# Reordering the TensorE and VectorE end-of-phase schedules of the first layer

A Trainium2 kernel in raw Bass, reviewed for correctness before it was run.

## The reference

~~~python
import numpy as np
import jax
import jax.numpy as jnp
def _softmax(x, axis=-1):
    return jax.nn.softmax(x, axis=axis)
def _gelu(x):
    return jax.nn.gelu(x, approximate=True)
def _silu(x):
    return jax.nn.silu(x)
def _sigmoid(x):
    return jax.nn.sigmoid(x)
def _layernorm(x, axis=-1, eps=1e-05):
    m = jnp.mean(x, axis=axis, keepdims=True)
    v = jnp.var(x, axis=axis, keepdims=True)
    return (x - m) / jnp.sqrt(v + eps)
def _scatter_add(tgt, idx, src, axis=0):
    return tgt.at[idx].add(src)
def _segment_sum(src, seg, n):
    return jax.ops.segment_sum(src, seg, n)
kernel_name = 'mk_xattn_ffn_d2_seqx_r4_3944a2'
def setup_inputs(seed: int=0):
    np.random.seed(seed)
    _w = jnp.asarray
    def _rec_inputs():
        import jax
        import jax.numpy as jnp
        _rk = jax.random.key(seed)
        x = -0.0003929 + 0.9999 * jax.random.normal(jax.random.fold_in(_rk, 1), (64, 128, 256), jnp.float32)
        _lenS = 128 - jax.random.randint(jax.random.fold_in(_rk, 7), (64,), 0, max(1, 128 // 4) + 1, jnp.int32)
        _lenS2 = 128 - jax.random.randint(jax.random.fold_in(_rk, 8), (64,), 0, max(1, 128 // 4) + 1, jnp.int32)
        _ctx_768P = jax.random.normal(jax.random.fold_in(_rk, 11), (64, 16, 192), jnp.float32)
        _ctx_768c = jax.random.dirichlet(jax.random.fold_in(_rk, 511), 0.3 * jnp.ones((16,), jnp.float32), (64, 128))
        _ctx_768t = jnp.einsum('bsk,bkd->bsd', _ctx_768c, _ctx_768P)
        _ctx_768t = _ctx_768t * jax.lax.rsqrt(jnp.mean(jnp.square(_ctx_768t)) + 1e-12) * 0.953939
        ctx_768 = 0.00095986 + 0.999812 * (_ctx_768t + 0.3 * jax.random.normal(jax.random.fold_in(_rk, 611), (64, 128, 192), jnp.float32))
        _validS = jnp.arange(128)[None, :] < _lenS[:, None]
        _validS2 = jnp.arange(128)[None, :] < _lenS2[:, None]
        _causal = jnp.tril(jnp.ones((128, 128), dtype=bool))
        mask_BxS2_bf1 = jnp.ones((64, 128), dtype=bool)
        return (x, ctx_768, mask_BxS2_bf1)
    x, ctx_768, mask_BxS2_bf1 = _rec_inputs()
    def _L0_xattn_setup():
        import jax, jax.numpy as jnp
        import numpy as np
        DIM = 256
        CTX_DIM = 192
        HEADS = 16
        key = jax.random.key(seed)
        ks = jax.random.split(key, 7)
        B, N, M = (4, 1024, 64)
        x = jax.random.normal(ks[0], (B, N, DIM), dtype=jnp.float32)
        context = jax.random.normal(ks[1], (B, M, CTX_DIM), dtype=jnp.float32)
        context_mask = jnp.ones((B, M), dtype=bool)
        s_d = 1.0 / np.sqrt(DIM)
        s_c = 1.0 / np.sqrt(CTX_DIM)
        Wq = jax.random.normal(ks[2], (DIM, DIM), dtype=jnp.float32) * s_d
        Wk = jax.random.normal(ks[3], (CTX_DIM, DIM), dtype=jnp.float32) * s_c
        Wv = jax.random.normal(ks[4], (CTX_DIM, DIM), dtype=jnp.float32) * s_c
        Wo = jax.random.normal(ks[5], (DIM, DIM), dtype=jnp.float32) * s_d
        return {'x': x, 'context': context, 'context_mask': context_mask, 'Wq': Wq, 'Wk': Wk, 'Wv': Wv, 'Wo': Wo}
    _L0_xattn_all = _L0_xattn_setup()
    _L0_xattn_in = {k: v for k, v in _L0_xattn_all.items() if k in ('Wq', 'Wk', 'Wv', 'Wo')}
    del _L0_xattn_all
    def _L0_ffn_setup():
        import jax, jax.numpy as jnp
        import numpy as np
        D_MODEL = 256
        EXPERT_DIM = 1024
        N_EXPERTS = 8
        CAP_FACTOR = 0.5
        key = jax.random.key(seed)
        ks = jax.random.split(key, 7)
        inp = {'input': jax.random.normal(ks[0], (4, 1024, D_MODEL), dtype=jnp.float32), 'w_switch': jax.random.normal(ks[1], (D_MODEL, N_EXPERTS), dtype=jnp.float32) * 0.02, 'b_switch': jnp.zeros((N_EXPERTS,), jnp.float32), 'w1': jax.random.normal(ks[2], (N_EXPERTS, D_MODEL, EXPERT_DIM), dtype=jnp.float32) * 0.02, 'b1': jnp.zeros((N_EXPERTS, EXPERT_DIM), jnp.float32), 'w2': jax.random.normal(ks[3], (N_EXPERTS, EXPERT_DIM, D_MODEL), dtype=jnp.float32) * 0.02, 'b2': jnp.zeros((N_EXPERTS, D_MODEL), jnp.float32)}
        return inp
    _L0_ffn_all = _L0_ffn_setup()
    _L0_ffn_in = {k: v for k, v in _L0_ffn_all.items() if k in ('w_switch', 'b_switch', 'w1', 'b1', 'w2', 'b2')}
    del _L0_ffn_all
    def _L1_xattn_setup():
        import jax, jax.numpy as jnp
        import numpy as np
        IMAGE_DIM = 256
        TEXT_DIM = 192
        NUM_HEADS = 16
        HEAD_DIM = IMAGE_DIM // NUM_HEADS
        key = jax.random.key(seed)
        ks = jax.random.split(key, 14)
        B, N, M = (4, 1024, 128)
        s_img = 1.0 / np.sqrt(IMAGE_DIM)
        s_txt = 1.0 / np.sqrt(TEXT_DIM)
        s_ff = 1.0 / np.sqrt(2 * IMAGE_DIM)
        return {'x': jax.random.normal(ks[0], (B, N, IMAGE_DIM), jnp.float32), 'y': jax.random.normal(ks[1], (B, M, TEXT_DIM), jnp.float32), 'Wq': jax.random.normal(ks[2], (IMAGE_DIM, IMAGE_DIM), jnp.float32) * s_img, 'bq': jax.random.normal(ks[3], (IMAGE_DIM,), jnp.float32) * s_img, 'Wk': jax.random.normal(ks[4], (TEXT_DIM, IMAGE_DIM), jnp.float32) * s_txt, 'bk': jax.random.normal(ks[5], (IMAGE_DIM,), jnp.float32) * s_txt, 'Wv': jax.random.normal(ks[6], (TEXT_DIM, IMAGE_DIM), jnp.float32) * s_txt, 'bv': jax.random.normal(ks[7], (IMAGE_DIM,), jnp.float32) * s_txt, 'W1': jax.random.normal(ks[8], (IMAGE_DIM, 2 * IMAGE_DIM), jnp.float32) * s_img, 'b1': jax.random.normal(ks[9], (2 * IMAGE_DIM,), jnp.float32) * s_img, 'W2': jax.random.normal(ks[10], (2 * IMAGE_DIM, IMAGE_DIM), jnp.float32) * s_ff, 'b2': jax.random.normal(ks[11], (IMAGE_DIM,), jnp.float32) * s_ff}
    _L1_xattn_all = _L1_xattn_setup()
    _L1_xattn_in = {k: v for k, v in _L1_xattn_all.items() if k in ('Wq', 'bq', 'Wk', 'bk', 'Wv', 'bv', 'W1', 'b1', 'W2', 'b2')}
    del _L1_xattn_all
    def _L1_ffn_setup():
        import jax, jax.numpy as jnp
        import numpy as np
        NUM_NOD = 6
        MAX_PREV = 5
        NUM_EDGE = 20
        D = 256
        H = 8
        LN_EPS = 1e-06
        def _layernorm(x, g, b):
            mu = jnp.mean(x, axis=-1, keepdims=True)
            var = jnp.mean(jnp.square(x - mu), axis=-1, keepdims=True)
            return (x - mu) * jax.lax.rsqrt(var + LN_EPS) * g + b
        def _mha(q, k, v, wq, wk, wv, wo):
            B, S, d = q.shape
            dh = d // H
            qh = (q @ wq).reshape(B, S, H, dh)
            kh = (k @ wk).reshape(B, S, H, dh)
            vh = (v @ wv).reshape(B, S, H, dh)
            scores = jnp.einsum('bqhd,bkhd->bhqk', qh, kh) / jnp.sqrt(jnp.asarray(dh, q.dtype))
            attn = jax.nn.softmax(scores, axis=-1)
            ctx = jnp.einsum('bhqk,bkhd->bqhd', attn, vh).reshape(B, S, d)
            return ctx @ wo
        key = jax.random.key(seed)
        ks = jax.random.split(key, 12)
        B, S = (8, 256)
        scale = 1.0 / np.sqrt(D)
        return {'inputs': jax.random.normal(ks[0], (B, S, D), jnp.float32), 'ew': jax.random.uniform(ks[1], (NUM_NOD, 3), jnp.float32), 'act_w': jax.random.uniform(ks[2], (NUM_NOD,), jnp.float32), 'We': jax.random.normal(ks[3], (NUM_EDGE, D, D), jnp.float32) * scale, 'be': jnp.zeros((NUM_EDGE, D), jnp.float32), 'Wq': jax.random.normal(ks[4], (NUM_NOD, D, D), jnp.float32) * scale, 'Wk': jax.random.normal(ks[5], (NUM_NOD, D, D), jnp.float32) * scale, 'Wv': jax.random.normal(ks[6], (NUM_NOD, D, D), jnp.float32) * scale, 'Wo': jax.random.normal(ks[7], (NUM_NOD, D, D), jnp.float32) * scale, 'ln_g': jnp.ones((D,), jnp.float32), 'ln_b': jnp.zeros((D,), jnp.float32)}
    _L1_ffn_all = _L1_ffn_setup()
    _L1_ffn_in = {k: v for k, v in _L1_ffn_all.items() if k in ('ew', 'act_w', 'We', 'be', 'Wq', 'Wk', 'Wv', 'Wo', 'ln_g', 'ln_b')}
    del _L1_ffn_all
    return {'x': x, 'ctx_768': ctx_768, 'mask_BxS2_bf1': mask_BxS2_bf1, 'L0_xattn_Wq': _L0_xattn_in['Wq'], 'L0_xattn_Wk': _L0_xattn_in['Wk'], 'L0_xattn_Wv': _L0_xattn_in['Wv'], 'L0_xattn_Wo': _L0_xattn_in['Wo'], 'L0_ffn_w_switch': _L0_ffn_in['w_switch'], 'L0_ffn_b_switch': _L0_ffn_in['b_switch'], 'L0_ffn_w1': _L0_ffn_in['w1'], 'L0_ffn_b1': _L0_ffn_in['b1'], 'L0_ffn_w2': _L0_ffn_in['w2'], 'L0_ffn_b2': _L0_ffn_in['b2'], 'L1_xattn_Wq': _L1_xattn_in['Wq'], 'L1_xattn_bq': _L1_xattn_in['bq'], 'L1_xattn_Wk': _L1_xattn_in['Wk'], 'L1_xattn_bk': _L1_xattn_in['bk'], 'L1_xattn_Wv': _L1_xattn_in['Wv'], 'L1_xattn_bv': _L1_xattn_in['bv'], 'L1_xattn_W1': _L1_xattn_in['W1'], 'L1_xattn_b1': _L1_xattn_in['b1'], 'L1_xattn_W2': _L1_xattn_in['W2'], 'L1_xattn_b2': _L1_xattn_in['b2'], 'L1_ffn_ew': _L1_ffn_in['ew'], 'L1_ffn_act_w': _L1_ffn_in['act_w'], 'L1_ffn_We': _L1_ffn_in['We'], 'L1_ffn_be': _L1_ffn_in['be'], 'L1_ffn_Wq': _L1_ffn_in['Wq'], 'L1_ffn_Wk': _L1_ffn_in['Wk'], 'L1_ffn_Wv': _L1_ffn_in['Wv'], 'L1_ffn_Wo': _L1_ffn_in['Wo'], 'L1_ffn_ln_g': _L1_ffn_in['ln_g'], 'L1_ffn_ln_b': _L1_ffn_in['ln_b']}
def reference(x, ctx_768, mask_BxS2_bf1, L0_xattn_Wq, L0_xattn_Wk, L0_xattn_Wv, L0_xattn_Wo, L0_ffn_w_switch, L0_ffn_b_switch, L0_ffn_w1, L0_ffn_b1, L0_ffn_w2, L0_ffn_b2, L1_xattn_Wq, L1_xattn_bq, L1_xattn_Wk, L1_xattn_bk, L1_xattn_Wv, L1_xattn_bv, L1_xattn_W1, L1_xattn_b1, L1_xattn_W2, L1_xattn_b2, L1_ffn_ew, L1_ffn_act_w, L1_ffn_We, L1_ffn_be, L1_ffn_Wq, L1_ffn_Wk, L1_ffn_Wv, L1_ffn_Wo, L1_ffn_ln_g, L1_ffn_ln_b):
    import jax
    import jax.numpy as jnp
    def _L0_xattn_ref(x, context, context_mask, Wq, Wk, Wv, Wo):
        import jax, jax.numpy as jnp
        import numpy as np
        DIM = 256
        CTX_DIM = 192
        HEADS = 16
        B, N, _ = x.shape
        M = context.shape[1]
        hd = DIM // HEADS
        scale = hd ** (-0.5)
        q = (x @ Wq).reshape(B, N, HEADS, hd).transpose(0, 2, 1, 3)
        k = (context @ Wk).reshape(B, M, HEADS, hd).transpose(0, 2, 1, 3)
        v = (context @ Wv).reshape(B, M, HEADS, hd).transpose(0, 2, 1, 3)
        scores = jnp.einsum('bhid,bhjd->bhij', q, k) * scale
        max_neg = -jnp.finfo(scores.dtype).max
        scores = jnp.where(context_mask[:, None, None, :], scores, max_neg)
        attn = jax.nn.softmax(scores, axis=-1)
        out = jnp.einsum('bhij,bhjd->bhid', attn, v)
        out = out.transpose(0, 2, 1, 3).reshape(B, N, DIM)
        return out @ Wo
    def _L0_ffn_ref(input, w_switch, b_switch, w1, b1, w2, b2):
        import jax, jax.numpy as jnp
        import numpy as np
        D_MODEL = 256
        EXPERT_DIM = 1024
        N_EXPERTS = 8
        CAP_FACTOR = 0.5
        B, S, D = input.shape
        T = B * S
        E = b_switch.shape[0]
        capacity = int(CAP_FACTOR * T / E)
        x = input.reshape(T, D)
        logits = x @ w_switch + b_switch
        probs = jax.nn.softmax(logits, axis=-1)
        pmax = probs.max(axis=-1)
        routes = probs.argmax(axis=-1)
        oh = (routes[:, None] == jnp.arange(E)[None, :]).astype(jnp.int32)
        pos = (jnp.cumsum(oh, axis=0) * oh).sum(-1) - 1
        keep = pos < capacity
        slot = jnp.where(keep, routes * capacity + pos, E * capacity)
        buf = jnp.zeros((E * capacity + 1, D), x.dtype).at[slot].set(x)
        buf_e = buf[:E * capacity].reshape(E, capacity, D)
        h = jax.nn.relu(jnp.einsum('ecd,edh->ech', buf_e, w1) + b1[:, None, :])
        y = jnp.einsum('ech,ehd->ecd', h, w2) + b2[:, None, :]
        y_flat = jnp.concatenate([y.reshape(E * capacity, D), jnp.zeros((1, D), x.dtype)], axis=0)
        out = jnp.where(keep[:, None], y_flat[slot], x)
        scale = pmax / jax.lax.stop_gradient(pmax)
        out = out * scale[:, None]
        return out.reshape(B, S, D)
    def _L1_xattn_ref(x, y, Wq, bq, Wk, bk, Wv, bv, W1, b1, W2, b2):
        import jax, jax.numpy as jnp
        import numpy as np
        IMAGE_DIM = 256
        TEXT_DIM = 192
        NUM_HEADS = 16
        HEAD_DIM = IMAGE_DIM // NUM_HEADS
        B, N, _ = x.shape
        M = y.shape[1]
        q = (x @ Wq + bq).reshape(B, N, NUM_HEADS, HEAD_DIM)
        k = (y @ Wk + bk).reshape(B, M, NUM_HEADS, HEAD_DIM)
        v = (y @ Wv + bv).reshape(B, M, NUM_HEADS, HEAD_DIM)
        scale = 1.0 / np.sqrt(HEAD_DIM)
        scores = jnp.einsum('bnhd,bmhd->bhnm', q, k) * scale
        attn = jax.nn.softmax(scores, axis=-1)
        out = jnp.einsum('bhnm,bmhd->bnhd', attn, v).reshape(B, N, IMAGE_DIM)
        h = jax.nn.relu(out @ W1 + b1)
        return h @ W2 + b2
    def _L1_ffn_ref(inputs, ew, act_w, We, be, Wq, Wk, Wv, Wo, ln_g, ln_b):
        import jax, jax.numpy as jnp
        import numpy as np
        NUM_NOD = 6
        MAX_PREV = 5
        NUM_EDGE = 20
        D = 256
        H = 8
        LN_EPS = 1e-06
        def _layernorm(x, g, b):
            mu = jnp.mean(x, axis=-1, keepdims=True)
            var = jnp.mean(jnp.square(x - mu), axis=-1, keepdims=True)
            return (x - mu) * jax.lax.rsqrt(var + LN_EPS) * g + b
        def _mha(q, k, v, wq, wk, wv, wo):
            B, S, d = q.shape
            dh = d // H
            qh = (q @ wq).reshape(B, S, H, dh)
            kh = (k @ wk).reshape(B, S, H, dh)
            vh = (v @ wv).reshape(B, S, H, dh)
            scores = jnp.einsum('bqhd,bkhd->bhqk', qh, kh) / jnp.sqrt(jnp.asarray(dh, q.dtype))
            attn = jax.nn.softmax(scores, axis=-1)
            ctx = jnp.einsum('bhqk,bkhd->bqhd', attn, vh).reshape(B, S, d)
            return ctx @ wo
        nodes = {-1: inputs}
        lind = 0
        for c in range(NUM_NOD):
            nsrc = min(c + 1, MAX_PREV)
            snode = c - nsrc
            eq, ek, ev = (lind + nsrc - 1, lind, lind + nsrc // 2)
            in_q, in_k, in_v = (c - 1, snode, snode + nsrc // 2)
            q = ew[c, 0] * (nodes[in_q] @ We[eq] + be[eq])
            k = ew[c, 1] * (nodes[in_k] @ We[ek] + be[ek])
            v = ew[c, 2] * (nodes[in_v] @ We[ev] + be[ev])
            o = _mha(q, k, v, Wq[c], Wk[c], Wv[c], Wo[c])
            nodes[c] = act_w[c] * o + q
            lind += nsrc
        out = nodes[NUM_NOD - 1]
        return _layernorm(out, ln_g, ln_b)
    x = x + _L0_xattn_ref(_layernorm(x, axis=-1), ctx_768, mask_BxS2_bf1, L0_xattn_Wq, L0_xattn_Wk, L0_xattn_Wv, L0_xattn_Wo)
    x = x + _L0_ffn_ref(_layernorm(x, axis=-1), L0_ffn_w_switch, L0_ffn_b_switch, L0_ffn_w1, L0_ffn_b1, L0_ffn_w2, L0_ffn_b2)
    x = x + _L1_xattn_ref(_layernorm(x, axis=-1), ctx_768, L1_xattn_Wq, L1_xattn_bq, L1_xattn_Wk, L1_xattn_bk, L1_xattn_Wv, L1_xattn_bv, L1_xattn_W1, L1_xattn_b1, L1_xattn_W2, L1_xattn_b2)
    x = x + _L1_ffn_ref(_layernorm(x, axis=-1), L1_ffn_ew, L1_ffn_act_w, L1_ffn_We, L1_ffn_be, L1_ffn_Wq, L1_ffn_Wk, L1_ffn_Wv, L1_ffn_Wo, L1_ffn_ln_g, L1_ffn_ln_b)
    return x
_drawn_inputs = setup_inputs
def setup_inputs(seed=0):
    import zlib
    import numpy as np
    out = dict(_drawn_inputs(seed))
    spreads = {'L0_ffn_b_switch': (0.0, 0.1),
     'L0_ffn_b1': (0.0, 0.5),
     'L0_ffn_b2': (0.0, 0.1),
     'L1_ffn_be': (0.0, 0.1),
     'L1_ffn_ln_g': (1.0, 0.2),
     'L1_ffn_ln_b': (0.0, 0.1)}
    factors = {'L1_xattn_bq': 8.0,
     'L1_xattn_bk': 200.0,
     'L1_xattn_b1': 2.702,
     'L1_ffn_Wq': 200.0,
     'L1_ffn_Wk': 200.0}
    for name, (base, spread) in spreads.items():
        noise = np.random.default_rng([zlib.crc32(name.encode()), seed]).standard_normal(out[name].shape)
        drawn = base * np.exp(spread * noise) if base else spread * noise
        out[name] = jnp.asarray(drawn.astype(out[name].dtype))
    for name, factor in factors.items():
        out[name] = (out[name] * factor).astype(out[name].dtype)
    return out
~~~

## The kernel before

This version failed with a data race:

~~~text
RaceCondition: Single-core race (core 0)
READ(a_xn1T) without proper synchronization with prior op WRITE(a_xn1T) which is DVE instruction #1287, but this READ is only synchronized with DVE instructions through #1286.
Prior Instruction I-5976 : DVE TensorCopy wait:S[a_product_made]>=262 out=[dt.float32@a_xn1T_set:[[512, 128], [1, 512]]] in=[dt.float32@a_product1_set:[[512, 128], [1, 512]]]  update:S[a_product_used]++1
Current Instruction I-12198 :  PE Matmult wait:S[a_product_used]>=260 out=[dt.float32@a_product3_set:[[512, 128], [1, 8]]] in=[dt.float32@a_wsw_set:[[16, 128], [1, 8]], dt.float32@a_xn1T_set:[[512, 128], [1, 128]]] start_tensor_calc=True stop_tensor_calc=False tile_size=(128, 128) tile_position=(0, 0) 
~~~

Parts that the change does not touch are left out, as marked.

~~~python
from contextlib import ExitStack
import numpy as np
import concourse.bass as bass
from concourse import mybir
F32 = mybir.dt.float32
BF16 = mybir.dt.bfloat16
U8 = mybir.dt.uint8
U32 = mybir.dt.uint32
ALU = mybir.AluOpType
ACT = mybir.ActivationFunctionType
AX = mybir.AxisListType
P = 128
PAIR = 2
ROWS = 4
NEG = 2.0 ** 127
class Tally:
    def __init__(self, turn=0, per=0, base=0):
        self.past, self.n = turn * per + base, 0
    def up(self, k=1):
        self.n += k
        return self.past + self.n
    def now(self):
        return self.past + self.n
def consts_array():
    i = np.arange(P)
    parts = [np.eye(P), i[:, None] <= i[None, :], np.ones((P, P)),
             (i % 32 < 16)[:, None], (i % 32 >= 16)[:, None],
             np.broadcast_to(np.arange(8), (P, 8)), np.full((P, 2), -0.5),
             np.full((P, 2), 1e-5), np.full((P, 2), 1e-6)]
    return np.concatenate([np.asarray(a, np.float32) for a in parts], 1)
C_ID, C_TRI, C_ONE, C_EVEN, C_ODD, C_IOTA, C_HALF, C_EPS5, C_EPS6, C_END = \
    0, 128, 256, 384, 385, 386, 394, 396, 398, 400
BANKS = 4
NODES, MAX_PREV, CELL_HEADS = 6, 5, 8
KINDS = 5
FUSED_FIRST = 6
TO_Q, TO_K, TO_V, EDGE, OUT = range(KINDS)
def rows_of(ap, j):
    return ap.rearrange("(g b) t d -> g t b d", b=PAIR)[j]
def half_rows(a):
    return a.rearrange("(c p) n -> p c n", p=P)
def fuse_load(eng, io, fused, n, early):
    c, k, edge = fused[n]
    r = n % len(early["late"])
    weT, we = early["late"][r]
    eng.dma_start(weT, half_rows(io["edgesT"][edge])).then_inc(early["late_in"][r], 16)
    eng.dma_start(we, half_rows(io[("L1_ffn_Wq", "L1_ffn_Wk", "L1_ffn_Wv")[k]][c])).then_inc(early["late_in"][r], 16)
def cell_plan():
    plan, at = [], 0
    for c in range(NODES):
        n = min(c + 1, MAX_PREV)
        plan.append(dict(edge=(at + n - 1, at, at + n // 2), src=(c - 1, c - n, c - n + n // 2)))
        at += n
    return plan
def fused_weights(plan):
    return [(c, k, plan[c]["edge"][k]) for c in range(NODES) for k in (TO_Q, TO_K, TO_V)]
def unfold(table, jobs):
    order = [(t.rpartition(":")[0], int(t.rpartition(":")[2])) for t in table.split()]
    first, last = min(s for _, s in order), max(s for _, s in order)
    return [(name, k - s) for k in range(min(first, 0), jobs + last) for name, s in order if 0 <= k - s < jobs]
def ended(table, order, jobs):
    tail = [(t.rpartition(":")[0], jobs - int(t.rpartition(":")[2])) for t in table.split()]
    return [x for x in order if x not in tail] + tail
def headed(table, order):
    head = [(t.rpartition(":")[0], int(t.rpartition(":")[2])) for t in table.split()]
    return head + [x for x in order if x not in head]
def counted(order, test):
    n, at = 0, {}
    for name, j in order:
        if test(name):
            n += 1
            at[name, j] = n
    return at
FIRST_PE_ORDER = """
K:1 T0.1:3 S1:2 Tx:1 A:3 r.n:6 Q:1 O:3 T1.0:2 T0.0:2 S0:1 V:1 L:5 Tn:4 T1.1:2
"""
FIRST_DVE_ORDER = """
r.oh:5 S0.i0:1 K^:0 S0.i1:1 S1.x0:1 Tx^:0 S1.x1:1 S1.x3:1 S1.i0:1 A^:2 r.n^:5 S1.x2:1 S1.i1:1 Q^:0 S1.i3:1
O^:2 S0.i3:1 S1.i2:1 st1:2 S0.i2:1 S0.x0:0 S0.x1:0 S0.x3:0 V^:0 L^:4 r.sh:4 mk:-1 st:-1 S0.x2:0 Tn^:3
"""
FIRST_ACT_ORDER = """
S1.e1:1 S1.e3:1 S1.e2:1 T1^0:1 T1^1:1 T0^0:1 T0^1:1 S0.e0:0 S0.e1:0 S0.e3:0 r.ex:4 T1^2:1 S0.e2:0 T1^3:1
T0^3:1 T0^2:1 S1.e0:0
"""
FIRST_POOL_ORDER = """
rs:1 nm:1 rs1:4 S0.n0:2 nm1:4 S0.n1:2 S1.n0:2 S1.n1:2 S1.n3:2 S1.n2:2 S0.n3:2 S0.n2:2 put:9
"""
FIRST_PE_TAIL = """
A:1 O:1 L:3 Tn:2 F0:1 Tn:1 r.n:3 L:2 B0:1 L:1 F1:1 B1:1 r.n:1 F2:1 B2:1 F3:1 B3:1 F4:1 B4:1 F5:1 B5:1
"""
FIRST_DVE_TAIL = """
A^:1 O^:1 st1:1 L^:3 r.sh:3 Tn^:2 F0^:1 r.oh:3 Tn^:1 r.n^:3 L^:2 B0^:1 L^:1 r.sh:1 r.oh:1 F1^:1 B1^:1 r.n^:1
gate:1 F2^:1 B2^:1 F3^:1 B3^:1 F4^:1 B4^:1 F5^:1 B5^:1
"""
CAP_FACTOR = 0.5
OUT_OF_BOUNDS = 65536.0
def phase_first_layer(nc, io, scratch, keep, cst, consts_in, cell, first):
    x, ctx, mask, buf = io["x"], io["ctx_pairsT"], io["mask_BxS2_bf1"], scratch["buf"]
    B, T, D = x.shape
    E = io["L0_ffn_w_switch"].shape[1]
    CAP = int(CAP_FACTOR * B * T / E)
    JOBS = B // PAIR
    W2 = PAIR * T
    X_RING, ROW_RING, GROUP = 4, 6, 4
    MASK_JOBS, SENDS, RING = 4, 3, 3
    plan = cell_plan()
    fused = fused_weights(plan)
    SCALE = 1.0 / np.sqrt(D // CELL_HEADS)
    PAIRS_OF_HEADS = D // 32
    ends = sorted({*range(GROUP - 1, JOBS, GROUP), JOBS - 3, JOBS - 1})
    group_at = {j: k for k, j in enumerate(ends)}
    group_of = [sum(e < j for e in ends) for j in range(JOBS)]
    tiles_of = [(PAIR * (ends[k - 1] + 1 if k else 0), PAIR * (ends[k] + 1)) for k in range(len(ends))]
    def routed(order):
        return [(n, j) for n, j in order if not n.startswith("r.") or j in group_at]
    def masked(order):
        return [(n, j) for n, j in order if (n != "mk" or j % MASK_JOBS == 0)]
    on_pe, on_dve, on_act, on_pool = (masked(routed(unfold(t, JOBS))) for t in
                                      (FIRST_PE_ORDER, FIRST_DVE_ORDER, FIRST_ACT_ORDER, FIRST_POOL_ORDER))
    on_pe, on_dve = ended(FIRST_PE_TAIL, on_pe, JOBS), ended(FIRST_DVE_TAIL, on_dve, JOBS)
    def is_turn(n):
        return n[0] == "T" and n[1] in "01"
    def is_round(n):
        return n[0] == "S"
    def slots(n):
        return range(2 * int(n[-1]), 2 * int(n[-1]) + 2)
    n_prod = counted(on_pe, lambda n: not is_turn(n) and not is_round(n))
    n_turn = counted([(f"{n[:-2]}^{r}", j) for n, j in on_pe if is_turn(n) for r in slots(n)], lambda n: True)
    n_score = counted([(f"{n}.{r}", j) for n, j in on_pe if is_round(n) for r in range(ROWS)], lambda n: True)
    n_max = counted(on_dve, lambda n: is_round(n) and n[-2] == "x")
    n_inv = counted(on_dve, lambda n: is_round(n) and n[-2] == "i")
    n_used = counted(on_dve, lambda n: n[-1] == "^")
    n_exp = counted(on_act, lambda n: is_round(n))
    n_pT = counted(on_act, is_turn)
    n_norm = counted(on_pool, is_round)
    bank_of, filled_by = {}, []
    for n, j in on_pe:
        if is_turn(n):
            for r in slots(n):
                bank_of[f"{n[:-2]}^{r}", j] = len(filled_by)
                filled_by.append((f"{n[:-2]}^{r}", j))
        elif not is_round(n):
            bank_of[n + "^", j] = len(filled_by)
            filled_by.append((n + "^", j))
    rounds = [(n, j) for n, j in on_pe if is_round(n)]
    round_before = dict(zip(rounds[1:], rounds))
    def rows(ap, j):
        return ap.rearrange("(g b) t d -> g t b d", b=PAIR)[j]
    with ExitStack() as es:
        def sb(name, shape, dt=F32):
            return es.enter_context(nc.sbuf_tensor("a_" + name, [P] + shape, dt))
        def sem(name):
            return es.enter_context(nc.semaphore("a_" + name))
        wq, wk, wv, wo = (sb(n, [2, D]) for n in ("wq", "wk", "wv", "wo"))
        wsw, bsw = sb("wsw", [2, E]), sb("b_switch", [E])
        xt = sb("x", [X_RING, PAIR, D])
        xn, xT = sb("xn", [PAIR, D]), sb("xT", [2, W2])
        ct = sb("ctxT", [2, 2, W2])
        mku, mkb = sb("mask_u8", [2, MASK_JOBS * W2], U8), sb("mask_add", [2, MASK_JOBS * W2], BF16)
        one_row = sb("one_row", [P], BF16)
        stats, mv = sb("stats", [2, PAIR, 6]), sb("mean_var", [2, 2, PAIR, 2])
        veps, rstd = sb("var_eps", [2, 2, PAIR]), sb("rstd", [2, 2, PAIR])
        qT = sb("qT", [2, 2, W2])
        kE, kO = first["kT_even"], sb("kT_odd", [2, 2, W2])
        va = sb("v_even_odd", [2, PAIR, PAIRS_OF_HEADS, 4, 16])
        pr, pT = sb("probs", [2, PAIR, ROWS, 4, T]), sb("probsT", [PAIR, ROWS, 4, T])
        nmax, rsum, rinv = (sb(n, [2, PAIR, ROWS, 4]) for n in ("neg_max", "row_sum", "row_inv"))
        oT, xn1T = sb("oT", [2, W2]), sb("xn1T", [2, W2])
        xn1 = sb("xn1", [ROW_RING, PAIR, D])
        i8, before = sb("iota_less_E", [E]), sb("tokens_before", [B + 1, E])
        lg = sb("logits", [2 * PAIR * GROUP, E])
        weT, we = sb("edgeT", [RING, 2, D]), sb("edge_w", [RING, 2, D])
        zero = weT[:, 0].rearrange("p c n -> p (c n)")
        ew, aw, be, row5, fw, fb = (cell[n] for n in ("ew", "aw", "be", "row5", "w", "b"))
        e, pb, oh, at = (sb(n, [PAIR * GROUP, E]) for n in ("exp", "gate_probs", "one_hot", "place"))
        mx, pm = sb("mx", [PAIR * GROUP]), sb("pm", [B])
        route, pos, kept = (sb(n, [PAIR * GROUP]) for n in ("route", "pos", "kept"))
        S = [es.enter_context(nc.psum_tensor(f"a_scores{r}", [P, 4, T], F32)) for r in range(ROWS)]
        M = [es.enter_context(nc.psum_tensor(f"a_product{r}", [P, 4, T], F32)) for r in range(BANKS)]
        wq_in, wk_in, wv_in, wo_in, wsw_in, bsw_in = (sem(f"{n}_in") for n in ("wq", "wk", "wv", "wo", "wsw", "b_switch"))
        m_in = [sem(f"mask_in{p}") for p in range(2)]
        v_zeroed, ones_made, mask_made = sem("v_zeroed"), sem("ones_made"), sem("mask_made")
        small_in = sem("small_in")
        job_in = [sem(f"fuse_in{r}") for r in range(RING)]
        w1_in = sem("expert_w1_in")
        x_in, x1_out = ([sem(f"{n}{p}") for p in range(X_RING)] for n in ("x_in", "x1_out"))
        c_in, xn1_out = ([sem(f"{n}{p}") for p in range(2)] for n in ("ctx_in", "xn1_out"))
        sent = [sem(f"sent{p}") for p in range(SENDS)]
        prod, prod_used = sem("product_made"), sem("product_used")
        sco, max_made, exp_made, inv_made, norm_made = \
            sem("scores_made"), sem("max_made"), sem("exp_made"), sem("inv_made"), sem("norm_made")
        turned, pT_made = sem("turned_made"), sem("pT_made")
        xn_made, x1_made, xn1_made = sem("xn_made"), sem("x1_made"), sem("xn1_made")
        stat, var_made, veps_made, rstd_made = \
            ([sem(f"{n}{i}") for i in range(2)] for n in ("stats_made", "var_made", "veps_made", "rstd_made"))
        zero_made, buf_zeroed = sem("zero_made"), sem("buf_zeroed")
        step, shifted, exped, hot, slots_made = \
            sem("vector_step"), sem("shifted"), sem("exped"), sem("one_hot"), sem("slots_made")
        def bank(n, j):
            return M[bank_of[n, j] % BANKS]
        def head_strip(n):
            return int(n[1]), int(n[-1])
        block = es.enter_context(nc.Block())
        def halves(a):
            return a.rearrange("(c p) n -> p c n", p=P)
        @block.sync
        def _(sp):
            def fuse_load(n):
                c, k, edge = fused[n]
                sp.dma_start(weT[:, n % RING], halves(io["edgesT"][edge])).then_inc(job_in[n % RING], 16)
                sp.dma_start(we[:, n % RING], halves(io[("L1_ffn_Wq", "L1_ffn_Wk", "L1_ffn_Wv")[k]][c])).then_inc(job_in[n % RING], 16)
            def load(j):
                if j >= X_RING:
                    sp.wait_ge(xn1_made, j - X_RING + 1)
                    sp.wait_ge(x1_out[j % X_RING], 16 * (j // X_RING))
                sp.dma_start(xt[:, j % X_RING], rows(x, j)).then_inc(x_in[j % X_RING], 16)
                if j >= 2:
                    sp.wait_ge(prod, max(n_prod["K", j - 2], n_prod["V", j - 2]))
                sp.dma_start(ct[:, j % 2], halves(ctx[j])).then_inc(c_in[j % 2], 16)
            def store(j):
                sp.wait_ge(x1_made, j + 1)
                sp.dma_start(rows(scratch["x1"], j), xt[:, j % X_RING]).then_inc(x1_out[j % X_RING], 16)
                sp.wait_ge(xn1_made, j + 1)
                if j >= 2:
                    sp.wait_ge(xn1_out[j % 2], 16 * (j // 2))
                sp.dma_start(rows(scratch["xn1"], j), xn1[:, j % ROW_RING]).then_inc(xn1_out[j % 2], 16)
            def mask_rows(g):
                sp.dma_start(mku[:, g % 2], mask[2 * MASK_JOBS * g:2 * MASK_JOBS * (g + 1)].rearrange("b t -> (b t)")
                             .partition_broadcast(P)).then_inc(m_in[g % 2], 16)
            load(0)
            sp.dma_start(wv[:], halves(io["L0_xattn_Wv_rows"])).then_inc(wv_in, 16)
            sp.dma_start(wo[:], halves(io["L0_xattn_Wo"])).then_inc(wo_in, 16)
            load(1)
            sp.wait_ge(zero_made, 1)
            parts = buf.rearrange("(n p r) d -> n p (r d)", p=P, r=512 // D)
            for n in range(parts.shape[0]):
                sp.dma_start(parts[n], zero).then_inc(buf_zeroed, 16)
            mask_rows(1)
            for j in range(2, JOBS):
                load(j)
                if j % MASK_JOBS == 0 and j + MASK_JOBS < JOBS:
                    sp.wait_ge(mask_made, j // MASK_JOBS)
                    mask_rows(j // MASK_JOBS + 1)
                if j == 4:
                    sp.dma_start(ew[:], io["L1_ffn_ew"].rearrange("c k -> (c k)").partition_broadcast(P)
                                 .rearrange("p (c k) -> p c k", k=3)).then_inc(small_in, 16)
                    sp.dma_start(aw[:], io["L1_ffn_act_w"].partition_broadcast(P)).then_inc(small_in, 16)
                    sp.dma_start(be[:], io["be_cols"]).then_inc(small_in, 16)
                    sp.dma_start(row5[:], io["L1_ffn_be"][plan[-1]["edge"][0]].partition_broadcast(P)).then_inc(small_in, 16)
                if j == 12:
                    sp.wait_ge(buf_zeroed, 16 * parts.shape[0])
                    for n in range(RING):
                        fuse_load(n)
                if j == 16:
                    sp.dma_start(first["w1"], halves(io["L0_ffn_w1"][0])).then_inc(w1_in, 16)
                if j >= X_RING - 1:
                    store(j - X_RING + 1)
            for j in range(JOBS - X_RING + 1, JOBS - 1):
                store(j)
            for n in range(RING, FUSED_FIRST):
                sp.wait_ge(prod, n_prod[f"B{n - RING}", JOBS - 1])
                fuse_load(n)
            store(JOBS - 1)
            for p in range(SENDS):
                sp.wait_ge(sent[p], 16 * PAIR * len(range(p, JOBS, SENDS)))
            sp.dma_start(first["rows"], halves(buf[0:CAP])).then_inc(first["rows_in"], 16)
            sp.wait_ge(w1_in, 16)
            for p in range(X_RING):
                sp.wait_ge(x1_out[p], 16 * (JOBS // X_RING))
            for p in range(2):
                sp.wait_ge(xn1_out[p], 16 * (JOBS // 2))
        @block.gpsimd
        def _(pool):
            def rsqrt(i, j):
                pool.wait_ge(var_made[i], j + 1)
                nc.gpsimd.tensor_tensor(veps[:, i, j % 2], mv[:, i, j % 2, :, 1], cst[:, C_EPS5:C_EPS5 + 2], ALU.add).then_inc(veps_made[i], 1)
                pool.wait_ge(veps_made[i], j + 1)
                nc.gpsimd.tensor_tensor(rstd[:, i, j % 2], veps[:, i, j % 2], cst[:, C_HALF:C_HALF + 2], ALU.pow).then_inc(rstd_made[i], 1)
            def normal(src, dst, i, j, made):
                pool.wait_ge(rstd_made[i], j + 1)
                for b in range(PAIR):
                    k = nc.gpsimd.tensor_scalar(dst[:, b], src[:, b], mv[:, i, j % 2, b, 0:1], rstd[:, i, j % 2, b:b + 1],
                                                ALU.subtract, ALU.mult)
                k.then_inc(made, 1)
            last_slot = pool.to_reg(E * CAP - 1)
            nc.gpsimd.memset(zero, 0.0).then_inc(zero_made, 1)
            nc.gpsimd.memset(va[:], 0.0).then_inc(v_zeroed, 1)
            pool.wait_ge(consts_in, 16)
            for n, j in on_pool:
                if is_round(n):
                    b, r = head_strip(n)
                    pool.wait_ge(inv_made, n_inv[f"S{b}.i{r}", j])
# ... lines 293 to 352 left out
        def _(dve):
            V = nc.vector
# ... lines 355 to 380 left out
            for n, j in on_dve:
# ... lines 382 to 412 left out
                elif n == "O^":
                    V.tensor_tensor(xt[:, s], product(n, j), xt[:, s], ALU.add).then_inc(prod_used, 1)
                    dve.wait_ge(prod_used, n_used[n, j])
                    dve.sem_inc(x1_made, 1)
                elif n == "st1":
                    dve.wait_ge(x1_made, j + 1)
                    statistics(xt[:, s], 1, j)
                elif n == "Tn^":
                    V.tensor_copy(xn1T[:], product(n, j)).then_inc(prod_used, 1)
                elif n[0] == "F":
# ... lines 423 to 440 left out
                elif n[0:2] == "r.":
# ... lines 442 to 446 left out
                    def over_t(a):
                        return a.unsqueeze(1).broadcast_to([P, w, E])
                    if n == "r.sh":
                        dve.wait_ge(prod_used, n_used["L^", j])
                        l0 = t0 % (2 * PAIR * GROUP)
                        chain(V.tensor_reduce(mx[:, 0:w], lg[:, l0:l0 + w], AX.X, ALU.max))
                        V.tensor_tensor(pb[:, 0:w], lg[:, l0:l0 + w], over_e(mx), ALU.subtract).then_inc(shifted, 1)
                    elif n == "r.oh":
                        dve.wait_ge(exped, g + 1)
                        chain(V.tensor_reduce(mx[:, 0:w], e[:, 0:w], AX.X, ALU.add))
                        chain(V.reciprocal(mx[:, 0:w], mx[:, 0:w]))
                        chain(V.tensor_tensor(pb[:, 0:w], e[:, 0:w], over_e(mx), ALU.mult))
                        chain(V.tensor_reduce(pm[:, t0:t1], pb[:, 0:w], AX.X, ALU.max))
                        chain(V.tensor_tensor(oh[:, 0:w], pb[:, 0:w], over_e(pm[:, t0:t1]), ALU.is_equal))
                        chain(V.tensor_tensor(at[:, 0:w], oh[:, 0:w], over_t(i8[:]), ALU.mult))
                        chain(V.tensor_reduce(route[:, 0:w], at[:, 0:w], AX.X, ALU.min))
                        chain(V.tensor_tensor(oh[:, 0:w], over_t(i8[:]), over_e(route), ALU.is_equal))
                        for t in range(w):
                            k = V.tensor_tensor(before[:, t0 + t + 1], before[:, t0 + t], oh[:, t], ALU.add)
                            if t < w - 1:
                                chain(k)
                        k.then_inc(hot, 1)
                    else:
                        m = product(n, j).rearrange("p u w -> p (u w)")
                        V.tensor_tensor(at[:, 0:w], m[:, 0:w * E].rearrange("p (t e) -> p t e", e=E), oh[:, 0:w],
                                        ALU.mult).then_inc(prod_used, 1)
                        dve.wait_ge(prod_used, n_used[n, j])
# ... lines 474 to 481 left out
        def _(pe):
            ident = cst[:, C_ID:C_ID + P]
            T_ = nc.tensor
# ... lines 485 to 515 left out
            for n, j in on_pe:
# ... lines 517 to 559 left out
                elif n == "Tx":
                    pe.wait_ge(xn_made, j + 1)
                    turn_rows(product(n, j), xn).then_inc(prod, 1)
                elif n == "Tn":
                    pe.wait_ge(xn1_made, j + 1)
                    turn_rows(product(n, j), xn1[:, j % ROW_RING]).then_inc(prod, 1)
# ... lines 566 to 581 left out
                elif n == "L":
                    landed("Tn", j)
                    pe.wait_ge(wsw_in, 16)
                    project_rows(product(n, j), wsw, xn1T).then_inc(prod, 1)
                elif n == "r.n":
# ... lines 587 to 589 left out
                    pe.wait_ge(hot, g + 1)
                    T_.matmul(m, cst[:, C_TRI:C_TRI + P], oh[:, 0:t1 - t0], start=True, stop=False)
                    T_.matmul(m, cst[:, C_ONE:C_ONE + P], before[:, t0:t1], start=False, stop=True).then_inc(prod, 1)
                elif n[0] == "F":
# ... lines 594 to 608 left out
def phase_experts(nc, io, scratch, cst, cell, first, early):
    w1, w2 = io["L0_ffn_w1"], io["L0_ffn_w2"]
    E, D, H = w1.shape
    CAP = scratch["buf"].shape[0] // E
    NR = CAP // P
    HC = H // P
    YB = NR // 2
    HBANKS = 4
    plan = cell_plan()
    fused = fused_weights(plan)
    with ExitStack() as es:
        def sb(name, shape, dt=F32):
            return es.enter_context(nc.sbuf_tensor("e_" + name, [P] + shape, dt))
        def sem(name):
            return es.enter_context(nc.semaphore("e_" + name))
# ... lines 624 to 629 left out
        TB = [es.enter_context(nc.psum_tensor(f"e_turned{r}", [P, CAP], F32)) for r in range(2)]
        HB = [es.enter_context(nc.psum_tensor(f"e_hidden{r}", [P, CAP], F32)) for r in range(HBANKS)]
        Y = [es.enter_context(nc.psum_tensor(f"e_out{r}", [P, 2, D], F32)) for r in range(YB)]
# ... lines 633 to 756 left out
FRONT_NODES, JOBS_IN_FLIGHT, STORES_BEHIND = 2, 3, 5
PE_ORDER = """
# ... lines 759 to 763 left out
DVE_ORDER = """
# ... lines 765 to 773 left out
ACT_ORDER = """
# ... lines 775 to 781 left out
POOL_ORDER = """
# ... lines 783 to 787 left out
PE_HEAD = """
# ... lines 789 to 795 left out
ACT_HEAD = """
# ... lines 797 to 809 left out
DVE_HEAD = """
# ... lines 811 to 830 left out
POOL_HEAD = """
# ... lines 832 to 841 left out
SECOND_ROWS_BEHIND, SECOND_CONTEXT_BEHIND = 13, 15
def phase_second_layer(nc, io, scratch, keep, cell, cst, early, out):
    ctx = io["ctx_pairsT"]
    B, T, D = io["x"].shape
    JOBS = B // PAIR
    W2 = PAIR * T
    HID = io["L1_xattn_W1"].shape[1] // P
    plan = cell_plan()
    SLOT_OF = {-1: 0, 0: 1, 1: 2, 2: 3, 3: 0, 4: 1}
    LAST = NODES - 1
# ... lines 852 to 854 left out
    SCALE = 1.0 / np.sqrt(D // CELL_HEADS)
# ... lines 856 to 882 left out
    with ExitStack() as es:
        def sb(name, shape, dt=F32):
            return es.enter_context(nc.sbuf_tensor("c_" + name, [P] + shape, dt))
        def sem(name):
            return es.enter_context(nc.semaphore("c_" + name))
# ... lines 888 to 906 left out
        S = [es.enter_context(nc.psum_tensor(f"c_scores{r}", [P, 4, T], F32)) for r in range(ROWS)]
        M = [es.enter_context(nc.psum_tensor(f"c_product{r}", [P, 4, T], F32)) for r in range(BANKS)]
# ... lines 909 to 1040 left out
        def _(dve):
            V = nc.vector
# ... lines 1043 to 1162 left out
        def _(pe):
            ident = cst[:, C_ID:C_ID + P]
            T_ = nc.tensor
# ... lines 1166 to 1329 left out
def build(nc, io, out):
    B, T, D = io["x"].shape
    E = io["L0_ffn_w_switch"].shape[1]
    CAP = int(CAP_FACTOR * B * T / E)
    scratch = {n: nc.dram_tensor(n, s, F32, kind="Internal").ap() for n, s in (
        ("x1", (B, T, D)), ("xn1", (B, T, D)), ("buf", (E * CAP, D)), ("y", (E * CAP, D)))}
    with ExitStack() as es:
        def sb(name, shape, dt=F32):
            return es.enter_context(nc.sbuf_tensor(name, [P] + shape, dt))
        cst = sb("consts_sb", [C_END])
        keep = {"gate": sb("gates", [B]), "slots": sb("slots", [B], U32)}
        consts_in = es.enter_context(nc.semaphore("consts_in"))
# ... lines 1342 to 1346 left out
        first = {"w1": front_probs[:].rearrange("p r j t -> p (r j t)").rearrange("p (c n) -> p c n", c=2),
                 "kT_even": keys, "rows": keys[:].rearrange("p o u w -> p (o u) w"),
                 "rows_in": es.enter_context(nc.semaphore("e_rows_in0"))}
# ... lines 1350 to 1357 left out
        for n in ("wq", "wk", "wv", "w1", "w2", "column_biases", "row_biases", "rows0", "x0", "ctx0"):
            early[n + "_in"] = es.enter_context(nc.semaphore(f"c_{n}_in"))
# ... lines 1360 to 1362 left out
        early["late_in"] = [es.enter_context(nc.semaphore(f"c_fuse_in{r}")) for r in range(len(early["late"]))]
        phase_experts(nc, io, scratch, cst, cell, first, early)
        phase_second_layer(nc, io, scratch, keep, cell, cst, early, out)
_PLAIN = ["x", "ctx_768", "L0_xattn_Wq", "L0_xattn_Wk", "L0_xattn_Wv", "L0_xattn_Wo", "L0_ffn_w_switch",
# ... lines 1367 to 1390 left out
def kernel(**inputs):
# ... lines 1392 to 1395 left out
    io = {n[3:]: nc.dram_tensor(n, a.shape, mybir.dt.from_np(a.dtype), kind="ExternalInput").ap()
          for n, a in arrays.items()}
    out = nc.dram_tensor("out", io["x"].shape, F32, kind="ExternalOutput").ap()
# ... lines 1399 to 1401 left out
~~~

## The change

The first layer runs from static per-engine schedules, and two tail tables fix the order of the last jobs' routing work. The change places the second-to-last job's router projection (`L:2`) ahead of the last job's transpose (`Tn:1`) on TensorE, and makes the same move for `L^:2` and `Tn^:1` on VectorE. The single buffer `xn1T` then holds one job's transposed rows until that job's logits have been computed. Semaphore targets and PSUM banks are derived from the tables, so they follow the new order.

~~~diff
--- before.py
+++ after.py
@@ -85,12 +85,12 @@
 FIRST_POOL_ORDER = """
 rs:1 nm:1 rs1:4 S0.n0:2 nm1:4 S0.n1:2 S1.n0:2 S1.n1:2 S1.n3:2 S1.n2:2 S0.n3:2 S0.n2:2 put:9
 """
 FIRST_PE_TAIL = """
-A:1 O:1 L:3 Tn:2 F0:1 Tn:1 r.n:3 L:2 B0:1 L:1 F1:1 B1:1 r.n:1 F2:1 B2:1 F3:1 B3:1 F4:1 B4:1 F5:1 B5:1
+A:1 O:1 L:3 Tn:2 F0:1 L:2 Tn:1 r.n:3 B0:1 L:1 F1:1 B1:1 r.n:1 F2:1 B2:1 F3:1 B3:1 F4:1 B4:1 F5:1 B5:1
 """
 FIRST_DVE_TAIL = """
-A^:1 O^:1 st1:1 L^:3 r.sh:3 Tn^:2 F0^:1 r.oh:3 Tn^:1 r.n^:3 L^:2 B0^:1 L^:1 r.sh:1 r.oh:1 F1^:1 B1^:1 r.n^:1
+A^:1 O^:1 st1:1 L^:3 r.sh:3 Tn^:2 F0^:1 r.oh:3 L^:2 Tn^:1 r.n^:3 B0^:1 L^:1 r.sh:1 r.oh:1 F1^:1 B1^:1 r.n^:1
 gate:1 F2^:1 B2^:1 F3^:1 B3^:1 F4^:1 B4^:1 F5^:1 B5^:1
 """
 CAP_FACTOR = 0.5
 OUT_OF_BOUNDS = 65536.0
~~~

## The check

The check is the build for the chip, then a run in the instruction-level simulator with its race detector on. The run must end, and the outputs must be finite and agree with the reference within bounds. The ways it can end:

A. it passes
B. a data race: two accesses to the same memory (SBUF, PSUM or DRAM) that nothing orders, a PSUM bank conflict among them
C. a semaphore race: a wait that different increments can meet, or an increment or clear that is not ordered with a wait and can change what the wait sees
D. deadlock or hang: instructions wait on each other for ever, whether the build finds the cycle, the simulator stops, or the run times out
E. NaN or inf turns up in an output or on the way
F. wrong values: finite, but they differ from the reference by more than the check allows
G. a read of memory that was never written or still holds another tile's data, or an access out of bounds
H. the build refuses the kernel: no space, an operand or instruction that the hardware rules do not allow, or a check of the builder such as low-precision accumulation
I. the chip stops the program with an error

## The review, before the run

With `JOBS = 32`, the new tails read as follows.
- PE: A31 O31 L29 Tn30 F0 L30 Tn31 r.n29 B0 L31 F1 B1 r.n31 F2 B2 … B5.
- DVE: A^31 O^31 st1 L^29 r.sh29 Tn^30 F0^ r.oh29 L^30 Tn^31 r.n^29 B0^ L^31 r.sh31 r.oh31 F1^ B1^ r.n^31 gate F2^ … B5^.

**`xn1T`, the reported race.** It has one slot. `Tn^` writes it on DVE with `V.tensor_copy(xn1T[:], product(n, j))`, and `L` reads it on PE after `landed("Tn", j)`. It is enough for safety that each L(j) sits between Tn(j) and Tn(j+1) on PE.
- The steady table gives L28 then Tn29 in trip 33. The tail gives L29, Tn30, L30, Tn31, L31, so the rule holds for every job.
- DVE products number 8·32 + 9 + 12 = 277, and 17 of them follow Tn^30. That makes Tn^30 number 260, matching the wait in the error.
- The new numbers are F0^ 261, L^30 262, Tn^31 263, r.n^29 264, B0^ 265, L^31 266.
- L30 still waits for 260. Tn^31 now needs `product_made` 263, and L30's own increment is 262. The Trainium skill's TensorE page says matmuls complete in program order, so the overwrite follows the read.
- L31 waits for `product_used` 263, which is Tn^31 itself.

**PSUM banks.** Fills rotate through four banks in PE order. The move permutes three fills and keeps the total. DVE consumes in the same order as PE fills. If A31 is fill p, then L30 is p+5 and reuses O31's bank, Tn31 reuses L29's, r.n29 reuses Tn30's, and B0 reuses F0's. Each of these consumers stands earlier in the DVE tail. The body of the bank wait is not shown, but it is shared by every product.

**Deadlock.** L30 needs Tn^30, which precedes it and depends only on earlier PE work. r.n29 needs `hot` from r.oh29, which needs ACT's r.ex29 and DVE's r.sh29. No link in that chain waits for a later PE tail item. Tn31 needs Pool's nm1 31, in trip 35; the puts before it reach only job 26 in group 6, whose r.n^27 precedes the tail. The late `fuse_load` waits name B0, B1 and B2, and none of those depends on `store(31)`.

**`lg`.** It holds 16 tile rows. L^30 writes rows 12–13 and L^31 writes 14–15. r.sh29 reads 8–11. r.sh31 reads 12–15 after waiting for `n_used["L^", 31]`, which also covers L^30. Moving L^30 earlier overwrites nothing still needed.

**Routing buffers.** Groups 7 and 8 cover tiles 56–59 and 60–63. `oh` is rewritten by r.oh31 only after r.n^29, which waits for the PE product that read it. r.n29 reads `before[56:60]`, while r.oh31 writes 61–64. The order of these steps is unchanged.

**Fuse ring.** Slots are reloaded after B0, B1 and B2, with targets taken from `n_prod`. F0 and B0 keep their relative order, so the ring is unaffected.

**Semaphore targets.** `n_prod`, `n_used` and `bank_of` are recomputed from the tables, so no hard-coded count goes stale. Visible increments of `prod` come from PE and those of `prod_used` from DVE.

**PSUM accumulation and layout.** L30 issues the same `project_rows` as every other L. Its groups run one after another, so a later `start` clears bits only over a finished group. Shapes and dtypes do not change.

**Numerics.** No arithmetic changes. Job 30's logits now come from job 30's rows. Top-1 routing and the sharp attention are sensitive, but this edit does not touch them.

The place that deserves the least trust is what follows in time: the hidden F/B bodies, the expert phase and the second layer. The earlier run stopped near the end of the first phase, so it says nothing about the B bodies, the expert phase and the second layer. A second independent race there is the main remaining risk.

Chances: A 0.79, B 0.09, C 0.01, D 0.02, E 0.01, F 0.04, G 0.02, H 0.01, I 0.01.

Forecast: A

## The result

The version passed the check. It also gave the right result on a Trainium2 chip.

## Why

**The slot that raced.** `xn1T` has one slot. DVE fills it with `V.tensor_copy(xn1T[:], product(n, j))`, and PE reads it in `project_rows(product(n, j), wsw, xn1T)` after `landed("Tn", j)`. Nothing in that read stops the next job's copy. What can stop it is the place of `L(j)` ahead of `Tn(j+1)` on PE, or of `L^(j)` ahead of `Tn^(j+1)` on DVE; the old tails had neither for job 30.

**What the earlier run shows.** With `JOBS` at 32 there are 8·32 + 9 + 12 = 277 products counted by `prod` and `prod_used`. The old DVE tail has 17 of them after `Tn^:2`, so Tn^30 is number 260 and Tn^31 is 262. These are the two numbers in the report: the read waits for `a_product_used` 260 and the write waits for `a_product_made` 262.

The old PE tail put `Tn:1` and `r.n:3` ahead of `L:2`. `Tn^` for job 31 could then start while PE had not yet projected job 30.

The report's `#1286` also fits. In that tail `r.n:3` stood before `L:2` and waited for `hot`, so PE was ordered behind the end of `r.oh:3`. The next item on DVE was `Tn^:1`, the unordered write.

**Why the new order holds.** PE now runs Tn30 (260), F0 (261), L30 (262), Tn31 (263). DVE's copy of job 31 needs Tn31's product, so it needs `prod` at 263. L30's own `.then_inc(prod, 1)` is 262 and matmuls complete in order, so the read is over before the overwrite. In the other direction, L30 still waits for 260, and L31 waits for 263, which is Tn^31. The steady table already gives the same alternation through `L:5 Tn:4`.

**Banks.** Fills rotate over four banks in PE order. L30 reuses O31's bank, Tn31 reuses L29's, r.n29 reuses Tn30's and B0 reuses F0's. Each of those is consumed earlier in the DVE tail. `bank_of`, `n_prod` and `n_used` are computed from the tables, so no number had to be edited by hand.

**No new cycle.** In PE code order Tn30 precedes L30. L30 waits for Tn^30, which needs Tn30; the items ahead of Tn^30 in the DVE tail use products that PE issues before Tn30. r.n29 waits for `hot` from `r.oh:3`, which stands ahead of `L^:2` on DVE and depends on L29.

**The slips that would break it (not run).** Moving `L:2` ahead of `Tn:2` on PE would put the waiter L30 before Tn30. L30 would wait for Tn^30, Tn^30 would wait for Tn30, and Tn30 could not issue behind L30. Putting `Tn:1` back ahead of `L:2` in both tables restores the race.

By the counts, moving `L` in only one of the two tables would already order the `xn1T` accesses. The PE move makes 263 imply 262. The DVE move alone makes Tn^31 follow L^30, which waits for L30's product. That was not run either, and the passing run does not show that both moves were needed.

**Not settled.** The pass covers the whole program, so no second fault stopped this run. The bank wait and the F and B bodies are not printed, so their safety rests on the result. The printed lines do not show it.

## On a chip

A simulator pass is not a run on silicon: the Trainium skill's PSUM page says colliding accesses to one bank and quadrant raise an error and can corrupt data, and that a kernel starts with whatever has_written bits earlier work left. Here the version also gave the right result on a Trainium2 chip; how many runs were made is not shown.

## The review in hindsight

The forecast was right. The deciding step was "Tn^31 now needs `product_made` 263, and L30's own increment is 262." It joined the two engines through one counter. An earlier step had tied Tn^30 to the 260 in the report, so the numbering was checked against a run before being used for the new order.

One step is off by one. "the puts before it reach only job 26 in group 6" overlooks that `put:9` stands last in the Pool table. In trip 35, `nm1:4` for job 31 therefore runs before that trip's put, and the latest put ahead of it is job 25. Job 25 is also in group 6, so the conclusion stands.

The review used only the 260 from the report. The `#1286` would have given a second check, since it matches the end of `r.oh:3` reached through `hot`.

The rows given for L^30 in `lg` are an inference from the ring size. The remaining risk was placed in lines not printed, which was reasonable.

## What to carry to other kernels

When a static schedule shares a one-slot buffer, list its producers and consumers in each engine's order, the tail included, and check that each read comes before the fill of the next job. A wait that proves the data has arrived does not protect it from the next overwrite; look for the count that makes the overwriter wait for the reader. When a race report prints semaphore values, reproduce them from the tables first, then use the same count on the new order and recheck bank rotation and wait cycles.
